# A change to a kernel

A Trainium2 kernel in Tile for eight cores. Each change is traced through the code before it is run; then its result is given, and at the end why.

## The inputs

From the reference program:

~~~python
kernel_name = 'mk_macaron_d1_jaxref_r4_f051a0'
~~~

The reference program's inputs, by name, type and shape, before any split over the cores:

~~~text
L0_attn_x: bfloat16 [1, 2048, 512]
L0_attn_wq: bfloat16 [512, 512]
L0_attn_wk: bfloat16 [512, 128]
L0_attn_wv: bfloat16 [512, 128]
L0_attn_wo: bfloat16 [512, 512]
L0_ffn_router_w: bfloat16 [8, 512]
L0_ffn_w1: bfloat16 [8, 512, 256]
L0_ffn_w2: bfloat16 [8, 512, 256]
L0_ffn_w3: bfloat16 [8, 256, 512]
~~~

## The kernel

This version passes the check below.

~~~python
import math
import ml_dtypes
import numpy as np
from concourse import bass, mybir
F = mybir.dt.float32
B = mybir.dt.bfloat16
AF = mybir.ActivationFunctionType
AL = mybir.AluOpType
ENG = mybir.EngineType
T, D, QH, KVH, HD, G = 2048, 512, 16, 4, 32, 4
NE, DFF = 8, 256
NC_ = 8
TOK = T // NC_
P = 128
GROUPS = [list(range(8))]
EPS = 1e-5
def input_shard_spec():
    return {}
def _tables():
    freqs = 1.0 / 10000.0 ** (np.arange(0, HD, 2, dtype=np.float32) / HD)
    t = np.arange(T, dtype=np.float32)
    ang = t[:, None] * freqs[None, :]
    cos = np.tile(np.cos(ang), (1, 2))
    sin = np.tile(np.sin(ang), (1, 2))
    cs = np.zeros((NC_, P, 2 * TOK + 16), np.float32)
    for c in range(NC_):
        tok = 8 * np.arange(TOK) + c
        cs[c, :, :TOK] = np.tile(cos[tok].T, (4, 1))
        cs[c, :, TOK:2 * TOK] = np.tile(sin[tok].T, (4, 1))
        p = np.arange(P)
        tk = 8 * (p % 16) + p // 16
        tq = 8 * np.arange(16) + c
        cs[c, :, 2 * TOK:] = (tk[:, None] <= tq[None, :])
    rot = np.zeros((P, 2 * P), np.float32)
    rot[:, :P] = np.eye(P)
    for g in range(4):
        for d in range(16):
            rot[g * 32 + d + 16, P + g * 32 + d] = -1.0
            rot[g * 32 + d, P + g * 32 + d + 16] = 1.0
    bf = ml_dtypes.bfloat16
    return cs.astype(bf), rot.astype(bf)
def kernel(tc, ins, outs):
    nc = tc.nc
    out = outs[0]
    x = ins["L0_attn_x"]
    cs_np, rot_np = _tables()
    cs_d = nc.inline_tensor(cs_np, name="rope_mask_tables")
    rot_d = nc.inline_tensor(rot_np, name="rot_ident")
    pid = nc.sync.partition_id()
    from contextlib import ExitStack
    with ExitStack() as es:
        cst = es.enter_context(tc.sbuf_pool(name="cst", bufs=1))
        wk_ = es.enter_context(tc.sbuf_pool(name="wrk", bufs=2))
        ps = es.enter_context(tc.psum_pool(name="ps", bufs=1))
        es1 = ExitStack()
        ps1 = es1.enter_context(tc.psum_pool(name="ps1", bufs=1))
        xr = x[0].rearrange("(j r) d -> r j d", r=NC_)
        xin = [cst.tile([P, D], B, name=f"xin{t}") for t in range(2)]
        w1 = [cst.tile([P, 4, DFF], B, name=f"w1_{e}") for e in range(NE)]
        w2 = [cst.tile([P, 4, DFF], B, name=f"w2_{e}") for e in range(NE)]
        w3 = [cst.tile([P, 2, D], B, name=f"w3_{e}") for e in range(NE)]
        src = [(w1, "L0_ffn_w1"), (w2, "L0_ffn_w2"), (w3, "L0_ffn_w3")]
        def load_w(eng, i, e):
            tl, nm = src[i]
            eng.dma_start(out=tl[e][:], in_=ins[nm][e].rearrange("(k p) f -> p k f", p=P))
        ri = cst.tile([P, 2 * P], B, name="ri")
        rw = cst.tile([NE, D], B, name="rw")
        load_w(nc.scalar, 0, 0)
        nc.scalar.dma_start(out=ri[:], in_=rot_d[:, :])
        nc.scalar.dma_start(out=rw[:], in_=ins["L0_ffn_router_w"][:, :])
        for t in range(2):
            nc.sync.dma_start(out=xin[t][:], in_=xr[bass.ds(pid, 1), t * P:(t + 1) * P, :].rearrange("o p d -> (o p) d"))
        load_w(nc.sync, 1, 0)
        load_w(nc.sync, 2, 0)
        for e in range(1, NE):
            for i in range(3):
                load_w(nc.sync, i, e)
        wk = cst.tile([P, 4, P], B, name="wk")
        nc.sync.dma_start(out=wk[:], in_=ins["L0_attn_wk"].rearrange("(p k) f -> p k f", p=P))
        wv = cst.tile([P, 4, P], B, name="wv")
        nc.sync.dma_start(out=wv[:], in_=ins["L0_attn_wv"].rearrange("(p k) f -> p k f", p=P))
        cs = cst.tile([P, 2 * TOK + 16], B, name="cs")
        nc.sync.dma_start(out=cs[:], in_=cs_d[bass.ds(pid, 1), :, :].rearrange("o p d -> (o p) d"))
        wq = cst.tile([P, 4, D], B, name="wq")
        nc.sync.dma_start(out=wq[:], in_=ins["L0_attn_wq"].rearrange("(p k) f -> p k f", p=P))
        wo = cst.tile([P, 4, D], B, name="wo")
        nc.sync.dma_start(out=wo[:], in_=ins["L0_attn_wo"].rearrange("(k p) f -> p k f", p=P))
        es.enter_context(tc.manual_schedule(engines={ENG.PE, ENG.Activation, ENG.DVE, ENG.Pool}))
        ident = ri[:, 0:P]
        rotm = ri[:, P:2 * P]
        mtile = lambda name, shape=(P, 512), dt=F: ps.tile(list(shape), dt, name=name, tag="m", bufs=2)
        nhalf = cst.tile([P, 1], F, name="nhalf")
        nc.gpsimd.memset(nhalf[:], -0.5)
        t8 = []
        for t in range(2):
            q_ = cst.tile([P, 8], F, name=f"t8_{t}")
            nc.vector.memset(q_[:], 3.0e38)
            t8.append(q_)
        warm = cst.tile([P, D], B, name="warm")
        nc.vector.memset(warm[:], 0.0)
        wps = mtile("wps")
        for i in range(11):
            nc.tensor.matmul(wps[:], warm[:, 0:P], warm[:], start=True, stop=True)
        KT = [cst.tile([P, 8, NC_, 16], B, name=f"KT{t}") for t in range(2)]
        VA = [cst.tile([P, 8, KVH * (HD + 1)], B, name=f"VA{t}") for t in range(2)]
        ev = [cst.tile([P, NC_, D], B, name=f"ev{t}") for t in range(2)]
        cc = es.enter_context(tc.collective(
            replica_groups=GROUPS, shared_outs=[a[:] for a in KT + VA + ev], sems=4))
        scopy, vcopy = nc.scalar.copy, nc.vector.tensor_copy
        def ln_stats(src):
            st = wk_.tile([P, 6], F, name="st", tag="st")
            mv = wk_.tile([P, 2], F, name="mv", tag="mv")
            ve = wk_.tile([P, 1], F, name="ve", tag="ve")
            rs = wk_.tile([P, 1], F, name="rs", tag="rs")
            nc.vector.bn_stats(st[:], src)
            nc.vector.bn_aggr(mv[:], st[:])
            nc.vector.tensor_scalar_add(ve[:], mv[:, 1:2], EPS)
            nc.gpsimd.tensor_tensor(rs[:], ve[:], nhalf[:], op=AL.pow)
            return src, mv, rs
        def ln_norm(st):
            src, mv, rs = st
            xn = wk_.tile([P, D], B, name="xn", tag="xn")
            nc.vector.tensor_scalar(xn[:], src, mv[:, 0:1], rs[:], op0=AL.subtract, op1=AL.mult)
            return xn
        def transpose_to(dst, xn, eng, strided=False):
            tp = mtile("tp", (P, 4, P), B)
            for k in range(4):
                nc.tensor.transpose(tp[:, k, :], xn[:, k::4] if strided else xn[:, k * P:(k + 1) * P], ident)
            eng(dst, tp[:])
        def router_logits(t, xnT):
            lg = mtile("lg", (P, NE))
            for k in range(4):
                nc.tensor.matmul(lg[:], xnT[:, k, :], rwT[:, k, :], start=(k == 0), stop=(k == 3))
            l = wk_.tile([P, NE], F, name="l", tag="l")
            nc.vector.tensor_copy(l[:], lg[:])
            return l
        def router_weights(t, l):
            m8 = wk_.tile([P, 8], F, name="m8", tag="m8")
            nc.vector.max(m8[:], l[:])
            mid = wk_.tile([P, 1], F, name="mid", tag="mid")
            nc.vector.tensor_scalar(mid[:], m8[:, 0:1], m8[:, 1:2], -0.5, op0=AL.add, op1=AL.mult)
            th = wk_.tile([P, NE], F, name="th", tag="th")
            nc.scalar.activation(th[:], l[:], AF.Tanh, bias=mid[:], scale=1.0)
            nc.vector.tensor_copy(t8[t][:, 0:2], m8[:, 0:2])
            r = wk_.tile([P, NE], F, name="r", tag="r")
            nc.vector.match_replace(r[:], t8[t][:], l[:], -3.0e38)
            sel = wk_.tile([P, NE], F, name="sel", tag="sel")
            nc.vector.tensor_tensor(sel[:], r[:], l[:], op=AL.not_equal)
            c0 = wk_.tile([P, NE], F, name="c0", tag="c0")
            nc.vector.scalar_tensor_tensor(c0[:], th[:], 1.0, sel[:], op0=AL.add, op1=AL.mult)
            c = wk_.tile([P, NE], B, name="c", tag="c")
            nc.vector.tensor_scalar(c[:], c0[:], 0.25, None, op0=AL.mult)
            return c
        def router_bcast(c, cb, eng):
            for h in range(2):
                cp = mtile("cp", (P, 4, P))
                for e in range(4):
                    nc.tensor.matmul(cp[:, e, :], c[:, 4 * h + e:4 * h + e + 1].to_broadcast([P, P]), ident, start=True, stop=True)
                eng(cb[:, 4 * h:4 * h + 4, :], cp[:])
        done = {}
        class Expert:
            def __init__(self, e, xnT, cb, pool, tag, bufs):
                n = self.n = P
                self.e, self.xnT, self.cb = e, xnT, cb
                self.gv = pool.tile([P, 2, 2, n], F, name="gv", tag=tag, bufs=bufs)
            def mms(self, i, w):
                for f in range(2):
                    for k in range(4):
                        nc.tensor.matmul(self.gv[:, i, f, :], w[:, k, f * P:(f + 1) * P], self.xnT[:, k, :], start=(k == 0), stop=(k == 3))
            def mm(self, i):
                self.mms(i, (w1, w2)[i][self.e])
                return self
            def project(self):
                return self.mm(0).mm(1).silu()
            def silu(self):
                n = self.n
                th = wk_.tile([P, 2, n], F, name="fth", tag=f"fth{n}", bufs=3)
                nc.scalar.activation(th[:], self.gv[:, 0], AF.Tanh, scale=0.5)
                self.u = wk_.tile([P, 2, n], B, name="fu", tag=f"fu{n}", bufs=4)
                nc.vector.scalar_tensor_tensor(self.u[:], th[:], 1.0, self.gv[:, 0], op0=AL.add, op1=AL.mult)
                return self
            def combine(self):
                n = self.n
                uc = wk_.tile([P, 2, n], B, name="fuc", tag=f"fuc{n}", bufs=3)
                nc.vector.tensor_mul(uc[:], self.u[:], self.cb.unsqueeze(1).to_broadcast([P, 2, n]))
                self.h = wk_.tile([P, 2, n], B, name="fh", tag=f"fh{n}", bufs=12)
                nc.vector.scalar_tensor_tensor(self.h[:], uc[:], 0.5, self.gv[:, 1], op0=AL.mult, op1=AL.mult)
                return self
            def all(self):
                return self.project().combine()
            def down(self, acc, o=0):
                e, i = self.e, done.setdefault(id(acc), [0, acc])
                for f in range(2):
                    nc.tensor.matmul(acc[:], self.h[:, f, o:o + P], w3[e][:, f, :], start=(i[0] == 0 and f == 0), stop=(i[0] == NE - 1 and f == 1))
                i[0] += 1
        def ptile(name, tag, bufs=2):
            return ps.tile([P, D], F, name=name, tag=tag, bufs=bufs)
        xnTj = cst.tile([P, 4, 2, P], B, name="xnTj")
        cbj = cst.tile([P, NE, 2, P], B, name="cbj")
        st = [ln_stats(xin[t][:]) for t in range(2)]
        xn = [ln_norm(s_) for s_ in st]
        rwT = cst.tile([P, 4, NE], B, name="rwT")
        rps = mtile("rps", (P, 4, NE), B)
        for k in range(4):
            nc.tensor.transpose(rps[:, k, :], rw[:, k * P:(k + 1) * P], ri[0:NE, 0:NE])
        nc.scalar.copy(rwT[:], rps[:])
        for t in range(2):
            transpose_to(xnTj[:, :, t, :], xn[t], scopy)
        pd = []
        for kb in range(8):
            t_ = cst.tile([P, 4, 4, P], B, name=f"pd{kb}")
            if kb:
                nc.gpsimd.memset(t_[:, :, :, 0:16 * kb], 0.0)
            pd.append(t_)
        vb = [cst.tile([P, KVH, HD + 1], B, name=f"vb{t}") for t in range(2)]
        for t in range(2):
            nc.gpsimd.memset(vb[t][:], 1.0)
        acc1 = [ptile(f"acc1{t}", "o") for t in range(2)]
        x1 = [cst.tile([P, D], F, name=f"x1_{t}") for t in range(2)]
        xnT2 = [cst.tile([P, 4, P], B, name=f"xnT2_{t}") for t in range(2)]
        def ffn1(e, t):
            return Expert(e, xnTj[:, :, t, :], cbj[:, e, t, :], ps1, "gv", 4)
        cw = [router_weights(t, router_logits(t, xnTj[:, :, t, :])) for t in range(2)]
        first = [ffn1(0, 0).project(), ffn1(0, 1).project()]
        router_bcast(cw[0], cbj[:, :, 0, :], scopy)
        first.append(ffn1(1, 0).mm(0))
        router_bcast(cw[1], cbj[:, :, 1, :], scopy)
        first[2].mm(1).silu()
        for ex in first:
            ex.combine()
        queue = [(first[0], 0), (first[1], 1), (first[2], 0)]
        for e, t in [(2, 0), (1, 1), (3, 0), (4, 0), (5, 0), (2, 1), (6, 0), (7, 0), (3, 1), (4, 1)]:
            queue.append((ffn1(e, t).all(), t))
            ex, u = queue.pop(0)
            ex.down(acc1[u])
            if len(queue) > 2 and (e, t) != (4, 1):
                ex, u = queue.pop(0)
                ex.down(acc1[u])
        while queue[0][1] == 0:
            ex, u = queue.pop(0)
            ex.down(acc1[u])
        def ln2_stats(t):
            nc.vector.tensor_add(x1[t][:], acc1[t][:], xin[t][:])
            return ln_norm(ln_stats(x1[t][:]))
        wkr = cst.tile([P, 4, KVH, 2, HD // 2], B, name="wkr")
        wkv = wk[:].rearrange("p k (g i d) -> p k g i d", g=4, i=2)
        for k in range(4):
            nc.gpsimd.tensor_scalar_mul(wkr[:, k, :, 0, :], wkv[:, k, :, 1, :], -1.0)
            nc.gpsimd.tensor_copy(wkr[:, k, :, 1, :], wkv[:, k, :, 0, :])
        xnA = ln2_stats(0)
        wqp = cst.tile([P, 4, 4, KVH, HD], B, name="wqp")
        for k in range(4):
            nc.vector.tensor_copy(wqp[:, k, :, :, :], wq[:, k, :].rearrange("p (g h d) -> p h g d", g=4, h=4))
        kT = [cst.tile([P, P], B, name=f"kT{t}") for t in range(2)]
        qT = [cst.tile([P, 4, P], B, name=f"qT{t}") for t in range(2)]
        def cos_sin(t):
            return cs[:, t * P:(t + 1) * P], cs[:, TOK + t * P:TOK + (t + 1) * P]
        def kv(t):
            X = xnT2[t]
            cosb, sinb = cos_sin(t)
            pk = ps.tile([P, 3, P], F, name="pk", tag="m", bufs=2)
            for i in range(3):
                for k in range(4):
                    if i == 2:
                        nc.tensor.matmul(pk[:, 2, :], X[:, k, :], wv[:, k, :], start=(k == 0), stop=(k == 3))
                    else:
                        w = wk[:, k, :] if i == 0 else wkr[:, k].rearrange("p g i d -> p (g i d)")
                        nc.tensor.matmul(pk[:, i, :], w, X[:, k, :], start=(k == 0), stop=(k == 3))
            ka = wk_.tile([P, P], F, name="ka", tag="ka")
            kb_ = wk_.tile([P, P], F, name="kb", tag="kb")
            nc.scalar.copy(vb[t][:, :, 0:HD], pk[:, 2, :].rearrange("p (g d) -> p g d", g=4))
            nc.vector.tensor_mul(ka[:], pk[:, 0, :], cosb)
            nc.vector.tensor_mul(kb_[:], pk[:, 1, :], sinb)
            nc.vector.tensor_add(kT[t][:], ka[:], kb_[:])
            n = cc.remote_dma_broadcast_einops(KT[t][:], kT[t][:], remote_sem=cc.sems[t], repeat="R p (k j) -> S p k R j", sizes={"k": 8})
            n += cc.remote_dma_broadcast_einops(VA[t][:], vb[t][:].rearrange("p g d -> p (g d)"), remote_sem=cc.sems[t], repeat="R (k j) f -> S (R j) k f", sizes={"k": 8})
            cc.wait_inc(cc.sems[t], n, acquire=[KT[t][:], VA[t][:]])
        def q_proj(t, eng):
            X = xnT2[t]
            pq = ps.tile([P, 4, P], F, name="pq", tag="m", bufs=2)
            for h in range(4):
                for k in range(4):
                    nc.tensor.matmul(pq[:, h, :], wqp[:, k, h].rearrange("p g d -> p (g d)"), X[:, k, :], start=(k == 0), stop=(k == 3))
            qb = wk_.tile([P, 4, P], B, name="qb", tag="qb")
            eng(qb[:], pq[:])
            return qb
        def q_rope(t, qb):
            cosb, sinb = cos_sin(t)
            pr = ps.tile([P, 4, P], F, name="pr", tag="m", bufs=2)
            nc.tensor.matmul(pr[:], rotm, qb[:], start=True, stop=True)
            a = wk_.tile([P, 4, P], B, name="ra", tag="ra")
            b_ = wk_.tile([P, 4, P], B, name="rb", tag="rb")
            nc.vector.tensor_mul(a[:], qb[:], cosb.unsqueeze(1).to_broadcast([P, 4, P]))
            nc.vector.tensor_mul(b_[:], pr[:], sinb.unsqueeze(1).to_broadcast([P, 4, P]))
            nc.vector.tensor_add(qT[t][:], a[:], b_[:])
        def ffn1_b(e):
            queue.append((ffn1(e, 1).all(), 1))
            queue.pop(0)[0].down(acc1[1])
        ffn1_b(5)
        transpose_to(xnT2[0][:], xnA, scopy, strided=True)
        ffn1_b(6)
        kv(0)
        qb = q_proj(0, scopy)
        ffn1_b(7)
        q_rope(0, qb)
        for ex, u in queue:
            ex.down(acc1[1])
        xnB = ln2_stats(1)
        es1.close()
        es2 = ExitStack()
        ps2 = es2.enter_context(tc.psum_pool(name="ps2", bufs=1))
        scale = 1.0 / math.sqrt(HD)
        mask = cs[:, 2 * TOK:2 * TOK + 16]
        osb = [cst.tile([P, D], B, name=f"osb{t}") for t in range(2)]
        x2 = [cst.tile([P, D], F, name=f"x2_{t}") for t in range(2)]
        xnT3 = [cst.tile([P, 4, P], B, name=f"xnT3_{t}") for t in range(2)]
        cb2 = [cst.tile([P, NE, P], B, name=f"cb2_{t}") for t in range(2)]
        def attention(t, order, extra):
            o = [ps.tile([P, 8, HD + 1], F, name=f"o{i}", tag="o", bufs=2) for i in range(2)]
            def scores(kb, pt, gp):
                lo = max(0, 16 * (kb - 8 * t))
                kt = KT[kb // 8]
                s = ps2.tile([P, 2, 4, P], F, name="sc", tag="s", bufs=2)
                for gi in range(2):
                    g = 2 * gp + gi
                    nc.tensor.matmul(
                        s[:, gi, :, lo:P],
                        kt[32 * g:32 * g + 32, kb % 8, :, :].rearrange("p r j -> p (r j)"),
                        qT[t][32 * g:32 * g + 32, :, lo:P],
                        start=True, stop=True, tile_position=(32 * g, 0))
                nc.scalar.activation(pt[:, 2 * gp:2 * gp + 2, :, lo:P], s[:, :, :, lo:P], AF.Exp, scale=scale)
                if kb >= 8 * t:
                    dg = pt[:, 2 * gp:2 * gp + 2, :, lo:lo + 16].rearrange("p g h j -> p (g h) j")
                    nc.vector.tensor_mul(dg, dg, mask.unsqueeze(1).to_broadcast([P, 8, 16]))
            def pv(kb, pt, gp):
                for h in range(8):
                    g = 2 * gp + h // 4
                    nc.tensor.matmul(o[gp][:, h, :], pt[:, g, h % 4, :], VA[kb // 8][:, kb % 8, g * (HD + 1):(g + 1) * (HD + 1)],
                                     start=(kb == order[0] and h == 0), stop=(kb == order[-1]), skip_group_check=True)
            prev = None
            for i, kb in enumerate(order):
                diag = kb >= 8 * t
                pt = pd[kb - 8 * t] if diag else wk_.tile([P, 4, 4, P], B, name="pt", tag="pt", bufs=3)
                scores(kb, pt, 0)
                if diag:
                    scores(kb, pt, 1)
                if prev:
                    pv(*prev, 0)
                if not diag:
                    extra(i, 0)
                    scores(kb, pt, 1)
                if prev:
                    pv(*prev, 1)
                if diag:
                    extra(i, 0)
                extra(i, 1)
                prev = (kb, pt)
            for gp in range(2):
                pv(*prev, gp)
            for i in range(2):
                rd = wk_.tile([P, 8, 1], F, name="rd", tag="rd")
                nc.vector.reciprocal(rd[:], o[i][:, :, HD:HD + 1])
                nc.vector.tensor_mul(osb[t][:, 256 * i:256 * i + 256].rearrange("p (h d) -> p h d", h=8), o[i][:, :, 0:HD], rd[:].to_broadcast([P, 8, HD]))
        def out_proj(t, eng):
            oT = wk_.tile([P, 4, P], B, name="oT", tag="oT")
            transpose_to(oT[:], osb[t], eng)
            return oT
        def out_proj2(t, oT):
            po = mtile("po")
            for k in range(4):
                nc.tensor.matmul(po[:], oT[:, k, :], wo[:, k, :], start=(k == 0), stop=(k == 3))
            nc.vector.tensor_add(x2[t][:], po[:], x1[t][:])
            return ln_norm(ln_stats(x2[t][:]))
        box = {}
        def extra_a(i, part):
            if part == 0:
                return
            if i == 1:
                transpose_to(xnT2[1][:], xnB, vcopy, strided=True)
            elif i == 2:
                kv(1)
            elif i == 3:
                box["qb"] = q_proj(1, vcopy)
            elif i == 4:
                q_rope(1, box["qb"])
        attention(0, list(range(8)), extra_a)
        ha = []
        def ffn2_a(e):
            return Expert(e, xnT3[0][:], cb2[0][:, e, :], ps, "m", 2)
        def extra_b(i, part):
            if i >= 9:
                if part == 0:
                    ha.append(ffn2_a(i - 9).mm(0))
                else:
                    ha[-1].mm(1).silu().combine()
                return
            if part == 0:
                return
            if i == 1:
                box["oT"] = out_proj(0, vcopy)
            elif i == 2:
                box["xn"] = out_proj2(0, box["oT"])
            elif i == 5:
                transpose_to(xnT3[0][:], box["xn"], vcopy)
            elif i == 6:
                box["c"] = router_weights(0, router_logits(0, xnT3[0][:]))
            elif i == 8:
                router_bcast(box["c"], cb2[0][:], vcopy)
        attention(1, [0] + list(range(8, 16)) + list(range(1, 8)), extra_b)
        es2.close()
        ps3 = es.enter_context(tc.psum_pool(name="ps3", bufs=1))
        yb = [cst.tile([P, D], B, name=f"yb{t}") for t in range(2)]
        ov = out[0].rearrange("(t p r) d -> t p r d", t=2, r=NC_)
        def finish(t, acc):
            nc.vector.tensor_add(yb[t][:], acc[:], x2[t][:])
            n = cc.remote_dma_broadcast_einops(ev[t][:], yb[t][:], remote_sem=cc.sems[2 + t], repeat="R p f -> S p R f")
            cc.wait_inc(cc.sems[2 + t], n, acquire=[ev[t][:]])
            nc.sync.dma_start(out=ov[t], in_=ev[t][:])
        accA = ps3.tile([P, D], F, name="accA", tag="acc", bufs=2)
        ha.append(ffn2_a(7).all())
        ha[0].down(accA)
        oT = out_proj(1, scopy)
        for e in range(1, 3):
            ha[e].down(accA)
        xnB = out_proj2(1, oT)
        for e in range(3, NE):
            ha[e].down(accA)
        transpose_to(xnT3[1][:], xnB, scopy)
        finish(0, accA)
        def ffn2_b(e):
            return Expert(e, xnT3[1][:], cb2[1][:, e, :], ps3 if e % 2 else ps, "gv" if e % 2 else "o", 2)
        cB = router_weights(1, router_logits(1, xnT3[1][:]))
        hb = [ffn2_b(e).project() for e in range(3)]
        router_bcast(cB, cb2[1][:], scopy)
        for ex in hb:
            ex.combine()
        accB = ps3.tile([P, D], F, name="accB", tag="acc", bufs=2)
        for e in range(3, NE):
            hb.append(ffn2_b(e).all())
            hb[e - 3].down(accB)
        for ex in hb[-3:]:
            ex.down(accB)
        finish(1, accB)
~~~

## The check

Each version is built for the chip and then run in the instruction-level simulator with its race detector on. The run must end, and the outputs must be finite and agree with the reference within bounds. A version can fail by a data race, a semaphore race, a deadlock, NaN or inf, wrong values, a read of memory that it has not written, or a refusal by the build. The simulator fills memory that was never written with NaN and refuses most reads of bytes that still belong to an earlier tile. Tile gives a tile its slot at its first write; tiles of one tag take their slots in the order in which the code first writes them, while other ready work may be reordered; a deadlock over slots is found when the kernel is built.

## Change 1, to the kernel above

~~~diff
--- before.py
+++ after.py
@@ -52,8 +52,6 @@
         cst = es.enter_context(tc.sbuf_pool(name="cst", bufs=1))
         wk_ = es.enter_context(tc.sbuf_pool(name="wrk", bufs=2))
         ps = es.enter_context(tc.psum_pool(name="ps", bufs=1))
-        es1 = ExitStack()
-        ps1 = es1.enter_context(tc.psum_pool(name="ps1", bufs=1))
         xr = x[0].rearrange("(j r) d -> r j d", r=NC_)
         xin = [cst.tile([P, D], B, name=f"xin{t}") for t in range(2)]
         w1 = [cst.tile([P, 4, DFF], B, name=f"w1_{e}") for e in range(NE)]
@@ -103,25 +101,29 @@
             nc.tensor.matmul(wps[:], warm[:, 0:P], warm[:], start=True, stop=True)
         KT = [cst.tile([P, 8, NC_, 16], B, name=f"KT{t}") for t in range(2)]
         VA = [cst.tile([P, 8, KVH * (HD + 1)], B, name=f"VA{t}") for t in range(2)]
-        ev = [cst.tile([P, NC_, D], B, name=f"ev{t}") for t in range(2)]
+        ev = [cst.tile([P, 2, NC_, 256], B, name=f"ev{t}") for t in range(2)]
         cc = es.enter_context(tc.collective(
-            replica_groups=GROUPS, shared_outs=[a[:] for a in KT + VA + ev], sems=4))
+            replica_groups=GROUPS, shared_outs=[a[:] for a in KT + VA + ev], sems=6))
         scopy, vcopy = nc.scalar.copy, nc.vector.tensor_copy
-        def ln_stats(src):
-            st = wk_.tile([P, 6], F, name="st", tag="st")
-            mv = wk_.tile([P, 2], F, name="mv", tag="mv")
-            ve = wk_.tile([P, 1], F, name="ve", tag="ve")
-            rs = wk_.tile([P, 1], F, name="rs", tag="rs")
-            nc.vector.bn_stats(st[:], src)
-            nc.vector.bn_aggr(mv[:], st[:])
-            nc.vector.tensor_scalar_add(ve[:], mv[:, 1:2], EPS)
-            nc.gpsimd.tensor_tensor(rs[:], ve[:], nhalf[:], op=AL.pow)
-            return src, mv, rs
-        def ln_norm(st):
-            src, mv, rs = st
-            xn = wk_.tile([P, D], B, name="xn", tag="xn")
-            nc.vector.tensor_scalar(xn[:], src, mv[:, 0:1], rs[:], op0=AL.subtract, op1=AL.mult)
-            return xn
+        class Norm:
+            def __init__(self, src):
+                self.src = src
+                self.mv = wk_.tile([P, 2], F, name="mv", tag="mv")
+                self.ve = wk_.tile([P, 1], F, name="ve", tag="ve")
+            def stats(self):
+                st = wk_.tile([P, 6], F, name="st", tag="st")
+                nc.vector.bn_stats(st[:], self.src)
+                nc.vector.bn_aggr(self.mv[:], st[:])
+                nc.vector.tensor_scalar_add(self.ve[:], self.mv[:, 1:2], EPS)
+                return self
+            def rstd(self):
+                self.rs = wk_.tile([P, 1], F, name="rs", tag="rs")
+                nc.gpsimd.tensor_tensor(self.rs[:], self.ve[:], nhalf[:], op=AL.pow)
+                return self
+            def scale(self):
+                self.xn = wk_.tile([P, D], B, name="xn", tag="xn")
+                nc.vector.tensor_scalar(self.xn[:], self.src, self.mv[:, 0:1], self.rs[:], op0=AL.subtract, op1=AL.mult)
+                return self
         def transpose_to(dst, xn, eng, strided=False):
             tp = mtile("tp", (P, 4, P), B)
             for k in range(4):
@@ -159,10 +161,10 @@
                 eng(cb[:, 4 * h:4 * h + 4, :], cp[:])
         done = {}
         class Expert:
-            def __init__(self, e, xnT, cb, pool, tag, bufs):
+            def __init__(self, e, xnT, cb, tag):
                 n = self.n = P
                 self.e, self.xnT, self.cb = e, xnT, cb
-                self.gv = pool.tile([P, 2, 2, n], F, name="gv", tag=tag, bufs=bufs)
+                self.gv = ps.tile([P, 2, 2, n], F, name="gv", tag=tag, bufs=2)
             def mms(self, i, w):
                 for f in range(2):
                     for k in range(4):
@@ -188,24 +190,38 @@
                 return self
             def all(self):
                 return self.project().combine()
-            def down(self, acc, o=0):
+            def down(self, acc, half=None):
+                c = slice(0, D) if half is None else slice(256 * half, 256 * half + 256)
                 e, i = self.e, done.setdefault(id(acc), [0, acc])
                 for f in range(2):
-                    nc.tensor.matmul(acc[:], self.h[:, f, o:o + P], w3[e][:, f, :], start=(i[0] == 0 and f == 0), stop=(i[0] == NE - 1 and f == 1))
-                i[0] += 1
+                    nc.tensor.matmul(acc[:, c], self.h[:, f, :], w3[e][:, f, c], start=(i[0] == 0 and f == 0), stop=(i[0] == NE - 1 and f == 1))
+                i[0] += half != 0
         def ptile(name, tag, bufs=2):
             return ps.tile([P, D], F, name=name, tag=tag, bufs=bufs)
-        xnTj = cst.tile([P, 4, 2, P], B, name="xnTj")
-        cbj = cst.tile([P, NE, 2, P], B, name="cbj")
-        st = [ln_stats(xin[t][:]) for t in range(2)]
-        xn = [ln_norm(s_) for s_ in st]
+        xnTj = [cst.tile([P, 4, P], B, name=f"xnTj{t}") for t in range(2)]
+        cbj = [cst.tile([P, NE, P], B, name=f"cbj{t}") for t in range(2)]
+        def ffn1(e, t, tag="s"):
+            return Expert(e, xnTj[t][:], cbj[t][:, e, :], tag)
+        n0, n1 = [Norm(xin[t][:]) for t in range(2)]
+        n0.stats().rstd()
+        n1.stats().rstd()
+        n0.scale()
+        n1.scale()
         rwT = cst.tile([P, 4, NE], B, name="rwT")
         rps = mtile("rps", (P, 4, NE), B)
         for k in range(4):
             nc.tensor.transpose(rps[:, k, :], rw[:, k * P:(k + 1) * P], ri[0:NE, 0:NE])
         nc.scalar.copy(rwT[:], rps[:])
-        for t in range(2):
-            transpose_to(xnTj[:, :, t, :], xn[t], scopy)
+        transpose_to(xnTj[0][:], n0.xn, scopy)
+        l0 = router_logits(0, xnTj[0][:])
+        exA = ffn1(0, 0).mm(0)
+        transpose_to(xnTj[1][:], n1.xn, scopy)
+        c0 = router_weights(0, l0)
+        exA.mm(1).silu()
+        l1 = router_logits(1, xnTj[1][:])
+        c1 = router_weights(1, l1)
+        exB = ffn1(0, 1).project()
+        router_bcast(c0, cbj[0][:], scopy)
         pd = []
         for kb in range(8):
             t_ = cst.tile([P, 4, 4, P], B, name=f"pd{kb}")
@@ -218,36 +234,32 @@
         acc1 = [ptile(f"acc1{t}", "o") for t in range(2)]
         x1 = [cst.tile([P, D], F, name=f"x1_{t}") for t in range(2)]
         xnT2 = [cst.tile([P, 4, P], B, name=f"xnT2_{t}") for t in range(2)]
-        def ffn1(e, t):
-            return Expert(e, xnTj[:, :, t, :], cbj[:, e, t, :], ps1, "gv", 4)
-        cw = [router_weights(t, router_logits(t, xnTj[:, :, t, :])) for t in range(2)]
-        first = [ffn1(0, 0).project(), ffn1(0, 1).project()]
-        router_bcast(cw[0], cbj[:, :, 0, :], scopy)
-        first.append(ffn1(1, 0).mm(0))
-        router_bcast(cw[1], cbj[:, :, 1, :], scopy)
-        first[2].mm(1).silu()
-        for ex in first:
-            ex.combine()
-        queue = [(first[0], 0), (first[1], 1), (first[2], 0)]
-        for e, t in [(2, 0), (1, 1), (3, 0), (4, 0), (5, 0), (2, 1), (6, 0), (7, 0), (3, 1), (4, 1)]:
-            queue.append((ffn1(e, t).all(), t))
-            ex, u = queue.pop(0)
-            ex.down(acc1[u])
-            if len(queue) > 2 and (e, t) != (4, 1):
-                ex, u = queue.pop(0)
-                ex.down(acc1[u])
-        while queue[0][1] == 0:
-            ex, u = queue.pop(0)
-            ex.down(acc1[u])
-        def ln2_stats(t):
-            nc.vector.tensor_add(x1[t][:], acc1[t][:], xin[t][:])
-            return ln_norm(ln_stats(x1[t][:]))
+        exA.combine()
+        queue = [exA, ffn1(1, 0).project()]
+        router_bcast(c1, cbj[1][:], vcopy)
+        exB.combine()
+        queue[1].combine()
+        for e in range(2, NE):
+            queue.append(ffn1(e, 0).all())
+            queue.pop(0).down(acc1[0])
+        bq = [exB]
+        def ffn1_b(e):
+            bq.append(ffn1(e, 1).all())
+            bq.pop(0).down(acc1[1])
+        queue.pop(0).down(acc1[0])
+        bq.append(ffn1(1, 1).all())
+        queue.pop(0).down(acc1[0])
+        nc.vector.tensor_add(x1[0][:], acc1[0][:], xin[0][:])
+        nA = Norm(x1[0][:]).stats()
         wkr = cst.tile([P, 4, KVH, 2, HD // 2], B, name="wkr")
         wkv = wk[:].rearrange("p k (g i d) -> p k g i d", g=4, i=2)
         for k in range(4):
             nc.gpsimd.tensor_scalar_mul(wkr[:, k, :, 0, :], wkv[:, k, :, 1, :], -1.0)
             nc.gpsimd.tensor_copy(wkr[:, k, :, 1, :], wkv[:, k, :, 0, :])
-        xnA = ln2_stats(0)
+        nA.rstd()
+        ffn1_b(2)
+        nA.scale()
+        ffn1_b(3)
         wqp = cst.tile([P, 4, 4, KVH, HD], B, name="wqp")
         for k in range(4):
             nc.vector.tensor_copy(wqp[:, k, :, :, :], wq[:, k, :].rearrange("p (g h d) -> p h g d", g=4, h=4))
@@ -293,22 +305,18 @@
             nc.vector.tensor_mul(a[:], qb[:], cosb.unsqueeze(1).to_broadcast([P, 4, P]))
             nc.vector.tensor_mul(b_[:], pr[:], sinb.unsqueeze(1).to_broadcast([P, 4, P]))
             nc.vector.tensor_add(qT[t][:], a[:], b_[:])
-        def ffn1_b(e):
-            queue.append((ffn1(e, 1).all(), 1))
-            queue.pop(0)[0].down(acc1[1])
+        transpose_to(xnT2[0][:], nA.xn, scopy, strided=True)
+        ffn1_b(4)
+        kv(0)
         ffn1_b(5)
-        transpose_to(xnT2[0][:], xnA, scopy, strided=True)
+        qb = q_proj(0, scopy)
         ffn1_b(6)
-        kv(0)
-        qb = q_proj(0, scopy)
+        q_rope(0, qb)
         ffn1_b(7)
-        q_rope(0, qb)
-        for ex, u in queue:
+        for ex in bq:
             ex.down(acc1[1])
-        xnB = ln2_stats(1)
-        es1.close()
-        es2 = ExitStack()
-        ps2 = es2.enter_context(tc.psum_pool(name="ps2", bufs=1))
+        nc.vector.tensor_add(x1[1][:], acc1[1][:], xin[1][:])
+        nB = Norm(x1[1][:]).stats().rstd().scale()
         scale = 1.0 / math.sqrt(HD)
         mask = cs[:, 2 * TOK:2 * TOK + 16]
         osb = [cst.tile([P, D], B, name=f"osb{t}") for t in range(2)]
@@ -320,7 +328,7 @@
             def scores(kb, pt, gp):
                 lo = max(0, 16 * (kb - 8 * t))
                 kt = KT[kb // 8]
-                s = ps2.tile([P, 2, 4, P], F, name="sc", tag="s", bufs=2)
+                s = ps.tile([P, 2, 4, P], F, name="sc", tag="s", bufs=2)
                 for gi in range(2):
                     g = 2 * gp + gi
                     nc.tensor.matmul(
@@ -331,7 +339,7 @@
                 nc.scalar.activation(pt[:, 2 * gp:2 * gp + 2, :, lo:P], s[:, :, :, lo:P], AF.Exp, scale=scale)
                 if kb >= 8 * t:
                     dg = pt[:, 2 * gp:2 * gp + 2, :, lo:lo + 16].rearrange("p g h j -> p (g h) j")
-                    nc.vector.tensor_mul(dg, dg, mask.unsqueeze(1).to_broadcast([P, 8, 16]))
+                    nc.gpsimd.tensor_mul(dg, dg, mask.unsqueeze(1).to_broadcast([P, 8, 16]))
             def pv(kb, pt, gp):
                 for h in range(8):
                     g = 2 * gp + h // 4
@@ -370,13 +378,13 @@
             for k in range(4):
                 nc.tensor.matmul(po[:], oT[:, k, :], wo[:, k, :], start=(k == 0), stop=(k == 3))
             nc.vector.tensor_add(x2[t][:], po[:], x1[t][:])
-            return ln_norm(ln_stats(x2[t][:]))
+            return Norm(x2[t][:])
         box = {}
         def extra_a(i, part):
             if part == 0:
                 return
             if i == 1:
-                transpose_to(xnT2[1][:], xnB, vcopy, strided=True)
+                transpose_to(xnT2[1][:], nB.xn, vcopy, strided=True)
             elif i == 2:
                 kv(1)
             elif i == 3:
@@ -386,7 +394,7 @@
         attention(0, list(range(8)), extra_a)
         ha = []
         def ffn2_a(e):
-            return Expert(e, xnT3[0][:], cb2[0][:, e, :], ps, "m", 2)
+            return Expert(e, xnT3[0][:], cb2[0][:, e, :], "m")
         def extra_b(i, part):
             if i >= 9:
                 if part == 0:
@@ -396,48 +404,56 @@
                 return
             if part == 0:
                 return
-            if i == 1:
+            if i == 0:
                 box["oT"] = out_proj(0, vcopy)
+            elif i == 1:
+                box["n"] = out_proj2(0, box["oT"]).stats()
             elif i == 2:
-                box["xn"] = out_proj2(0, box["oT"])
+                box["n"].rstd()
+            elif i == 3:
+                box["n"].scale()
+            elif i == 4:
+                transpose_to(xnT3[0][:], box["n"].xn, vcopy)
             elif i == 5:
-                transpose_to(xnT3[0][:], box["xn"], vcopy)
+                box["l"] = router_logits(0, xnT3[0][:])
             elif i == 6:
-                box["c"] = router_weights(0, router_logits(0, xnT3[0][:]))
+                box["c"] = router_weights(0, box["l"])
             elif i == 8:
                 router_bcast(box["c"], cb2[0][:], vcopy)
         attention(1, [0] + list(range(8, 16)) + list(range(1, 8)), extra_b)
-        es2.close()
-        ps3 = es.enter_context(tc.psum_pool(name="ps3", bufs=1))
         yb = [cst.tile([P, D], B, name=f"yb{t}") for t in range(2)]
         ov = out[0].rearrange("(t p r) d -> t p r d", t=2, r=NC_)
-        def finish(t, acc):
-            nc.vector.tensor_add(yb[t][:], acc[:], x2[t][:])
-            n = cc.remote_dma_broadcast_einops(ev[t][:], yb[t][:], remote_sem=cc.sems[2 + t], repeat="R p f -> S p R f")
-            cc.wait_inc(cc.sems[2 + t], n, acquire=[ev[t][:]])
-            nc.sync.dma_start(out=ov[t], in_=ev[t][:])
-        accA = ps3.tile([P, D], F, name="accA", tag="acc", bufs=2)
+        def finish(t, acc, h, sem):
+            c = slice(256 * h, 256 * h + 256)
+            nc.vector.tensor_add(yb[t][:, c], acc[:, c], x2[t][:, c])
+            n = cc.remote_dma_broadcast_einops(ev[t][:, h], yb[t][:, c], remote_sem=cc.sems[sem], repeat="R p f -> S p R f")
+            cc.wait_inc(cc.sems[sem], n, acquire=[ev[t][:, h]])
+            nc.sync.dma_start(out=ov[t][:, :, c], in_=ev[t][:, h])
+        accA = ptile("accA", "s")
         ha.append(ffn2_a(7).all())
         ha[0].down(accA)
         oT = out_proj(1, scopy)
         for e in range(1, 3):
             ha[e].down(accA)
-        xnB = out_proj2(1, oT)
+        nB = out_proj2(1, oT).stats().rstd().scale()
         for e in range(3, NE):
             ha[e].down(accA)
-        transpose_to(xnT3[1][:], xnB, scopy)
-        finish(0, accA)
+        transpose_to(xnT3[1][:], nB.xn, scopy)
+        for h in range(2):
+            finish(0, accA, h, 2 + h)
         def ffn2_b(e):
-            return Expert(e, xnT3[1][:], cb2[1][:, e, :], ps3 if e % 2 else ps, "gv" if e % 2 else "o", 2)
+            return Expert(e, xnT3[1][:], cb2[1][:, e, :], "o" if e % 2 else "m")
         cB = router_weights(1, router_logits(1, xnT3[1][:]))
         hb = [ffn2_b(e).project() for e in range(3)]
         router_bcast(cB, cb2[1][:], scopy)
         for ex in hb:
             ex.combine()
-        accB = ps3.tile([P, D], F, name="accB", tag="acc", bufs=2)
+        accB = ptile("accB", "s")
         for e in range(3, NE):
             hb.append(ffn2_b(e).all())
             hb[e - 3].down(accB)
-        for ex in hb[-3:]:
+        for ex in hb[-3:-1]:
             ex.down(accB)
-        finish(1, accB)
+        for h in range(2):
+            hb[-1].down(accB, half=h)
+            finish(1, accB, h, 4 + h)
~~~

### Trace

1. Inventory of the hunks, in order.
   - Pool `ps1` (tag "gv", 4 slots) goes.
   - `ev` becomes `[P, 2, NC_, 256]`; `sems=4` becomes 6.
   - `ln_stats`/`ln_norm` become class `Norm`, with the same wrk tags st, mv, ve, rs, xn.
   - `Expert` always allocates from `ps`, with a tag and `bufs=2`; `down` gains `half`.
   - `xnTj`/`cbj` are split per t; `ffn1` uses tag "s".
   - The FFN1 schedule is rewritten with `queue` and `bq`.
   - `ps2` goes; `sc` moves to `ps` tag "s". The diagonal mask multiply moves to `nc.gpsimd`.
   - `extra_b` steps are respread over i = 0..8.
   - `ps3` goes; `accA`/`accB` use tag "s"; `ffn2_b` uses "o" for odd e and "m" for even e.
   - `finish` works on column halves with semaphores 2..5.

2. PSUM space. Tag "m" holds tiles of at most 512 fp32, one bank, 2 slots: 2 banks. Tag "o" likewise: 2 banks. Tag "s" is sized by `sc`, `[P, 2, 4, P]` fp32 = 4096 B = 2 banks, 2 slots: 4 banks. The total is 8, which the Trainium skill's PSUM page gives as the whole memory. The three tags exactly fit.

3. Does `ffn1` with only two "s" slots stall? `exA` takes slot 0 and `exB` slot 1. The third tile, `ffn1(1, 0)`, is first written after `exA.combine()`, which reads `gv[:, 1]` last. That combine needs `cbj[0]`, filled by `router_bcast(c0, ...)` before it. Next `router_bcast(c1, cbj[1][:], vcopy)` uses "m", whose latest earlier tiles (tp, lg, cp) each have their copy already issued. `exB.combine()` and `queue[1].combine()` then free both "s" slots before e = 2. Later experts run `.all()`, so each frees its slot itself. No cycle arises here.

4. Are the accumulation counts right? `queue` starts with 2 entries; e = 2..7 appends six and pops six; two further pops make 8 downs into `acc1[0]`. `bq` starts with `exB`, gains (1,1), then `ffn1_b(2)` to `ffn1_b(7)` pop six, and the final loop takes two: 8 downs. So start falls at i[0]=0 and stop at 7, as `NE - 1` asks. `acc1[0]` and `acc1[1]` have separate "o" banks.

5. `Norm` slots: `n0` and `n1` take the two slots of mv, ve, rs and xn. `nA` writes mv after `n0.scale()` has read its own, and `nA.xn` reuses the slot of `n0.xn`, whose transposes are already issued. In `extra_b`, stats at i=1, rstd at 2, scale at 3 and transpose at 4 keep one Norm alive at a time. Each field is written before it is read.

6. Mask multiply on `nc.gpsimd`: `pt` and `cs` are SBUF tiles, both bf16, so the no-PSUM rule for that engine is met. ScalarE writes `pt` first and TensorE reads `dg` afterwards through tracked tile accesses. The operands pass.

7. `extra_b` timing: `out_proj(0, vcopy)` at i=0 reads `osb[0]`, written at the end of `attention(0)`. `cb2[0]` is filled at i=8 and first read by the combine at i=9. From i=9 to 15 each `ffn2_a` tile takes "m", and `silu().combine()` finishes it before the next one; no `cp` tile competes, since the broadcast came before. Seven experts, 0..6, are made, and `ffn2_a(7)` follows. This part closes.

8. Output halves: `ev[t][:, h]` is `[P, 8, 256]`, matching "S p R f" and `ov[t][:, :, c]`. Semaphores 2,3 serve t=0 and 4,5 serve t=1; each index is used once out of 6. `i[0] += half != 0` adds 1 for None, 0 for half 0 and 1 for half 1, so both halves of the last expert see i[0]=7. The DVE read of half 0 and the matmul into half 1 share a bank; Tile orders two engines on one bank within a tensor. How the group check treats a stop on half the columns is not shown.

9. The tail's slots: is every "m" tile freed before the next one needs it? `cB` uses `lg` in "m", freed by the copy into `l`. Then `hb = [ffn2_b(e).project() for e in range(3)]` with `"o" if e % 2 else "m"` gives e=0 "m", e=1 "o", e=2 "m". `project` is `self.mm(0).mm(1).silu()`, and `silu` reads only `self.gv[:, 0]`. The half `gv[:, 1]` is still to be read by `combine`. So after the list both "m" slots hold live tiles, those of e=0 and e=2.

10. Next comes `router_bcast(cB, cb2[1][:], scopy)`. For h=0 it calls `mtile("cp", (P, 4, P))`, tag "m", `bufs=2`. The first matmul into `cp` needs a slot, so it must wait for the release of `hb[0].gv`. That release waits for `hb[0].combine()`, whose last line reads `self.gv[:, 1]`.

11. Could that combine run ahead? It begins with `nc.vector.tensor_mul(uc[:], self.u[:], self.cb...)`, where `self.cb` is `cb2[1][:, 0, :]`. The only writer of those bytes is `eng(cb[:, 4 * h:4 * h + 4, :], cp[:])`, which reads `cp`. In code order too, the combine stands after the broadcast. The loop is therefore cp → slot → combine of e=0 → cb2[1] → cp. In the earlier version e=0 and e=2 took tag "o", so "m" stayed free for `cp`.

12. Weighing. The FFN1 slots, the counts, the mask multiply, the semaphores and the output shapes close. The group check on the half-column stop stays open, with no printed line against it. The cycle of steps 9 to 11 holds on every schedule, since it consists of data dependences and a two-slot tag whose tiles take their slots in the order in which the code first writes them, and a slot cycle is found when the kernel is built. The forecast is a deadlock over tag "m" at the second FFN's second token tile.

Verdict before the run: it deadlocks (chance of passing: 3 in 100).

### Result

The version deadlocked.

~~~text
concourse.bass_interp.DeadlockException: Deadlock detected!
Tile cp_1962 (needed by I-1963, InstMatmult from kernel.py::160) is waiting for a slot of tag 'm' of pool 'ps' (bufs=2); all of that tag's slots are held by gv_1899, gv_1941.
If the tiles on a line above must be live at the same time, raise bufs= for their tag or give some of them another tag.
Core 0, ins I-1964, InstMatmult from kernel.py::160 deadlocked waiting for instruction I-1963, InstMatmult from kernel.py::160 to start in instruction I-1964
Core 0, ins I-1965, InstMatmult from kernel.py::160 deadlocked waiting for instruction I-1964, InstMatmult from kernel.py::160 to start in instruction I-1965
Core 0, ins I-1967, InstTensorCopy from kernel.py::161 deadlocked waiting for instruction I-1964, InstMatmult from kernel.py::160 to complete in instruction I-1967
Core 0, ins I-1967, InstTensorCopy from kernel.py::161 deadlocked waiting for instruction I-1966, InstMatmult from kernel.py::160 to complete in instruction I-1967
Core 0, ins I-1967, InstTensorCopy from kernel.py::161 deadlocked waiting for instruction I-1965, InstMatmult 
~~~

## Why change 1 failed

Another version passed the same check. Against the failing version (the hunks that bear on the fault; 5 others are left out):

~~~diff
--- before.py
+++ after.py
@@ -440,20 +443,21 @@
             ha[e].down(accA)
         transpose_to(xnT3[1][:], nB.xn, scopy)
         for h in range(2):
-            finish(0, accA, h, 2 + h)
+            finish(0, accA[0][:, 256 * h:256 * h + 256], h, 2 + h)
         def ffn2_b(e):
-            return Expert(e, xnT3[1][:], cb2[1][:, e, :], "o" if e % 2 else "m")
+            return Expert(e, xnT3[1][:], cb2[1][:, e, :], "s" if e == 2 else "m" if e in (4, 6) else "o")
         cB = router_weights(1, router_logits(1, xnT3[1][:]))
         hb = [ffn2_b(e).project() for e in range(3)]
         router_bcast(cB, cb2[1][:], scopy)
         for ex in hb:
             ex.combine()
-        accB = ptile("accB", "s")
+        accB2 = ps.tile([P, 2, 512], F, name="accB", tag="s", bufs=2)
+        accB = [accB2[:, h, 0:256] for h in range(2)]
         for e in range(3, NE):
             hb.append(ffn2_b(e).all())
             hb[e - 3].down(accB)
         for ex in hb[-3:-1]:
             ex.down(accB)
         for h in range(2):
-            hb[-1].down(accB, half=h)
-            finish(1, accB, h, 4 + h)
+            hb[-1].down_part(accB[h], slice(256 * h, 256 * h + 256), NE - 1)
+            finish(1, accB[h], h, 4 + h)
~~~

The message names `cp`, tag "m" of pool "ps" with `bufs=2`, held by two `gv` tiles. They come from `"o" if e % 2 else "m"` in `ffn2_b`: in `hb = [ffn2_b(e).project() for e in range(3)]`, e=0 and e=2 take both "m" slots. `project` ends in `silu`, which reads only `self.gv[:, 0]`; `combine` still has to read `self.gv[:, 1]`. Next, `router_bcast(cB, cb2[1][:], scopy)` first writes `cp`, also tag "m". It waits for one `gv` to be released, hence for a `combine`; that reads `self.cb`, a slice of `cb2[1]`, whose only writer copies out of `cp`. The loop closes. The rule comes from the code and the message: a tag with two slots cannot serve a third tile while both holders wait on it.

The kernel before the change placed even e on "o" and odd e on `ps3`'s "gv", so "m" was free for `cp`. In the repair, `"s" if e == 2 else "m" if e in (4, 6) else "o"` puts e=0 and e=1 on "o" and e=2 on "s". Of these experts only e=4 and e=6 use tag "m", and they are made after the broadcast. This cures the cycle. The half-bank accumulator edits are not needed to break it.

On a chip. The build stops while the instructions are being ordered, so no program exists and nothing reaches a chip.

The trace in hindsight. The forecast was right, and by the reported cause. Steps 9 to 11 decided it: "both "m" slots hold live tiles, those of e=0 and e=2", `cp` waiting on them, and `cb2[1]` having no writer but the copy from `cp`. Recounted: 2 + 2 + 4 = 8 banks, 8 downs into each `acc1`, semaphores 2 to 5 of 6. Step 8 left the group check on the half-column stop open; the result does not settle it, since the build stopped first. The passing version no longer has that form: `accB` becomes two slices of a `[P, 2, 512]` tile, 512 fp32 or one bank apart.

To carry over. When pools are merged and tiles move to a shared tag, count the slots held by tiles whose last reader is still to come at each new allocation, and check whether that reader needs what the new tile produces.
